# A change to a kernel

A Trainium2 kernel in raw Bass. Each change is traced through the code before it is run; then its result is given, and at the end why.

## The inputs

The reference program's inputs, by name, type and shape:

~~~text
x: float32 [8, 100, 512]
ctx_1024: float32 [8, 722, 512]
L0_xattn_Wq: float32 [512, 512]
L0_xattn_bq: float32 [512]
L0_xattn_Wk: float32 [512, 512]
L0_xattn_bk: float32 [512]
L0_xattn_Wv: float32 [512, 512]
L0_xattn_bv: float32 [512]
L0_xattn_Wo: float32 [512, 512]
L0_xattn_bo: float32 [512]
L0_ffn_theta: float32 [512, 512]
L0_ffn_phi: float32 [512, 512]
L0_ffn_theta_noise: float32 [512, 512]
L0_ffn_phi_noise: float32 [512, 512]
~~~

## The kernel

This version passes the check below. Parts that the changes do not touch are left out, as marked.

~~~python
from contextlib import ExitStack
import concourse.bass as bass
from concourse import mybir
F32 = mybir.dt.float32
BF16 = mybir.dt.bfloat16
F16 = mybir.dt.float16
I32 = mybir.dt.int32
ALU = mybir.AluOpType
ACT = mybir.ActivationFunctionType
AX = mybir.AxisListType.X
AXY = mybir.AxisListType.XY
P = 128
# ... lines 13 to 22 stand in the diff
SUM_TOL = 1e-5
# ... lines 24 to 30 stand in the diff
    for _ in range(lead):
        next(w, None)
    for _ in a:
        for _ in range(every):
            next(w, None)
    for _ in w:
        pass
def build_kernel(nc, x, ctx_in, Wq, bq, Wk, bk, Wv, bv, Wo, bo, theta, phi, theta_noise, phi_noise, out):
    B, L, D = x.shape
    N = 722
    H = 16
    DH = D // H
    DC = D // P
    G = H // DC
    HH = H // 2
    NH = 2 * B
    NP = CK * KC
    HALF = N // 2
    SCALE = float(DH) ** -0.5
    NCAND = 8 * PIECES
    cuts = [N * i // PIECES for i in range(PIECES + 1)]
    assert D == DC * P and tuple(ctx_in.shape[2:]) == (KC, DC, CK)
    PHASES = range(-1, NH + 2)
    def units_of(i):
        return [(i, 0, HH)] if i < NH - 1 else [(i, 0, G), (i + 1, G, HH)]
# ... lines 56 to 98 left out
    with es:
        def sb(name, shape, dt=F32):
            return es.enter_context(nc.sbuf_tensor(name, shape, dt))
        def sem(name):
            return es.enter_context(nc.semaphore(name))
        wq, wo = sb("wq", [P, DC, D]), sb("wo", [P, DC, D])
        wk2, wv2 = sb("wk2", [P, 2, DC, D], F16), sb("wv2", [P, 2, DC, D], F16)
        wcos, wsin = sb("wcos", [P, DC, D]), sb("wsin", [P, DC, D])
        ctx_f = sb("ctx_f", [P, 3, DC, CK])
        ctx2 = sb("ctx2", [P, 2, DC, NP], F16)
        k_f = sb("k_f", [P, 2, HALF])
        ks = sb("ks", [P, 2, 2, N], F16)
        kst = sb("kst", [P, 3, HH, NP], F16)
        qn = sb("qn", [L, H, 3 * DH], F16)
        qst = sb("qst", [P, 2, H, L], F16)
        tt = sb("tt", [L, HH, 3], F16)
        t_rest = sb("t_rest", [L, 2, HH])
        v = sb("v", [P, 3, KC, D // 2])
        S = sb("S", [P, H, N])
        pT = sb("pT", [P, 3, 2, G * L])
        aT = sb("aT", [P, DC, L])
        xT = x2T = sb("xT", [P, DC, L])
        ident = sb("ident", [P, P])
        ident16 = sb("ident16", [P, L], F16)
        ones = sb("ones", [L, 1])
        bk_c, bv_c = sb("bk_c", [P, DC]), sb("bv_c", [P, DC])
# ... lines 125 to 129 left out
        q_f, x2n = sq[:, 0, :], sq[:, 1, :]
        cand = sb("cand", [L, HH, NCAND])
        dif, over = sb("dif", [L, HH, NCAND]), sb("over", [L, HH, NCAND], BF16)
        fold = sb("fold", [L, HH, 2 + NCAND // 2], BF16)
        tau = sb("tau", [L, 2, HH])
        f_sum, step_t, n_over, n_now = (sb(n, [L, HH]) for n in ("f_sum", "step_t", "n_over", "n_now"))
        zero, minus = sb("zero", [L, 1]), sb("minus", [L, 1])
        order_c, code, ranked = (sb(n, [1, HH]) for n in ("order_c", "code", "ranked"))
        ranked_i = sb("ranked_i", [1, HH], I32)
        again, againT = sb("again", [P, 32]), sb("againT", [P, 32])
        again_m = sb("again_m", [1, P // 32])
# ... lines 141 to 146 stand in the diff
        mask_row = over[:, :, :].rearrange("p g n -> p (g n)")[:, 0:N]
        s_flat = S[:, :, :].rearrange("p h n -> p (h n)")
        wk_f = s_flat[:, 0:DC * D].rearrange("p (c n) -> p c n", c=DC)
        wv_f = s_flat[:, HH * N:HH * N + DC * D].rearrange("p (c n) -> p c n", c=DC)
        v_flat = v[:, :, :, :].rearrange("p a k n -> p (a k n)")
        noise_c = v_flat[:, 0:DC * D].rearrange("p (c n) -> p c n", c=DC)
        ctx_first = s_flat[:, DC * D:DC * D + 3 * DC * CK].rearrange("p (k c n) -> p k c n", k=3, c=DC)
        noise_s = s_flat[:, HH * N + DC * D:HH * N + 2 * DC * D].rearrange("p (c n) -> p c n", c=DC)
        bq_r = att[0:1, :]
        turns = pT[:, :, :, :].rearrange("p a c n -> p (a c n)")[:, 0:DC * D].rearrange("p (c n) -> p c n", c=DC)
        ring2 = es.enter_context(nc.psum_tensor("ring2", [P, 2, 2, 512], F32))
        ring1 = es.enter_context(nc.psum_tensor("ring1", [P, 3, 512], F32))
        mix_bank = es.enter_context(nc.psum_tensor("mix_bank", [P, 512], F32))
        mix_ps, flag_ps = mix_bank[:, 0:L], mix_bank[0:1, P:P + HH]
        in_xq, in_xr, in_bias, in_bo = (sem(n) for n in ("in_xq", "in_xr", "in_bias", "in_bo"))
        in_ctx = [sem(f"in_ctx{n}") for n in range(3)]
        in_first = [sem(f"in_first{n}") for n in range(3)]
        kst_in = [sem(f"kst_in{n}") for n in range(2)]
# ... lines 165 to 173 stand in the diff
        mix_done, aT_ready = sem("mix_done"), sem("aT_ready")
        tau_ready, flag_ready, flag_sum, verified, tau_step, tau_split = (
            sem(n) for n in ("tau_ready", "flag_ready", "flag_sum", "verified", "tau_step", "tau_split"))
        step, fix, check_step = sem("step"), sem("fix"), sem("check_step")
        ln1_stat, ln1_sd, xn_ready = sem("ln1_stat"), sem("ln1_sd"), sem("xn_ready")
        ln2_stat, ln2_sd, x2n_ready = sem("ln2_stat"), sem("ln2_sd"), sem("x2n_ready")
        res_ready, x1_ready, sqsum_ready, root_ready, y_ready = (
            sem(n) for n in ("res_ready", "x1_ready", "sqsum_ready", "root_ready", "y_ready"))
        def seen1(key):
            return one[key] + 1
# ... lines 184 to 189 left out
        def _(sp):
            def weight(dst, src, done):
                sp.dma_start(dst, src.rearrange("(c p) n -> p c n", p=P)).then_inc(done, 16)
            def load_ctx(b, kc):
                n = KC * b + kc
                if 3 <= n < KC:
                    sp.dma_start(ctx_first[:, n - 3, :, :], ctx_in[b, :, kc, :, :]).then_inc(in_first[n - 3], 16)
                    return
                if n >= KC:
                    sp.wait_ge(ctx_lo_ready, n - 2 if n >= KC + 3 else n - 5)
                sp.dma_start(ctx_f[:, n % 3, :, :], ctx_in[b, :, kc, :, :]).then_inc(in_ctx[n % 3], 16)
            def load_xq(b):
                if b > 0:
                    sp.wait_ge(one_read, seen1(("xT", b - 1)))
                sp.dma_start(xq[:, :], x[b, :, :]).then_inc(in_xq, 16)
            def load_xr(b):
                if b > 0:
                    sp.wait_ge(x1_ready, b)
                sp.dma_start(xr[:, :], x[b, :, :]).then_inc(in_xr, 16)
            def stack_k(b, m):
                half = 2 * b + m // 2
                n = DC * b + m
                if half >= 3:
                    sp.wait_ge(two_full, two["st", half - 3, 1, KC // 2 - 1] + 1)
                sp.wait_ge(one_read, seen1(("k", b, m, 1)))
                for j in range(G):
                    rows, head = slice(DH * j, DH * (j + 1)), G * (m % 2) + j
                    for at in (0, 2 * DH):
                        sp.dma_start(kst[at:at + DH, half % 3, head, 0:N], ks[rows, n % 2, 0, :]).then_inc(kst_in[n % 2], 16)
                sp.wait_ge(k_lo_ready, k_use[b, m, 1] + 1)
                for j in range(G):
                    rows, head = slice(DH * j, DH * (j + 1)), G * (m % 2) + j
                    sp.dma_start(kst[DH:2 * DH, half % 3, head, 0:N], ks[rows, n % 2, 1, :]).then_inc(kst_in[n % 2], 16)
            def store(b):
                sp.wait_ge(y_ready, b + 1)
                sp.dma_start(out[b, :, :], att[:, :]).then_inc(stored, 16)
# ... lines 226 to 228 left out
            sp.dma_start(bq_r, bq.rearrange("(a n) -> a n", a=1)).then_inc(in_bias, 16)
            for dst, src in ((bk_c, bk), (bv_c, bv)):
                sp.dma_start(dst[:, :], src.rearrange("(m p) -> p m", p=P),
                             allow_slow_non_contiguous=True).then_inc(in_bias, 16)
            weight(wcos[:, :, :], theta, in_angle[0])
            weight(noise_c, theta_noise, in_angle[0])
            weight(wsin[:, :, :], phi, in_angle[1])
            weight(noise_s, phi_noise, in_angle[1])
            weight(wv_f, Wv, in_wv)
            stack_k(0, 0)
# ... lines 239 to 244 stand in the diff
                load_ctx(1, kc)
            for i in range(NH + 2):
# ... lines 247 to 270 left out
            sp.wait_ge(stored, 16 * B)
        @block.gpsimd
        def _(pool):
            pool.memset(ident[:, :], 0.0).then_inc(pool_const, 1)
            pool.wait_ge(pool_const, 1)
            pool.affine_select(out=ident[:, :], in_=ident[:, :], compare_op=ALU.not_equal, fill=1.0,
                               base=0, pattern=[[-1, P]], channel_multiplier=1).then_inc(pool_const, 1)
            pool.wait_ge(pool_const, 2)
            pool.tensor_scalar(ident16[:, :], ident[:, 0:L], 1.0, None, ALU.mult).then_inc(pool_const, 1)
            pool.wait_ge(pool_const, 3)
            pool.memset(ones[:, :], 1.0).then_inc(pool_const, 1)
            pool.wait_ge(pool_const, 4)
            pool.memset(one16[:, :], 1.0 / W_SCALE).then_inc(pool_const, 1)
# ... lines 284 to 292 stand in the diff
                pool.wait_ge(ctx_hi_ready, n + 1)
                pool.tensor_tensor(ctx2[:, 1, :, at], ctx_f[:, n % 3, :, :], ctx2[:, 0, :, at],
                                   ALU.subtract).then_inc(ctx_lo_ready, 1)
                pool.wait_ge(ctx_lo_ready, n + 1)
            def low_k(b, m, half):
                n, u = DC * b + m, k_use[b, m, half]
                at = slice(HALF * half, HALF * (half + 1))
                pool.wait_ge(one_read, seen1(("k", b, m, half)))
                pool.tensor_tensor(ks[:, n % 2, 1, at], k_f[:, u % 2, :], ks[:, n % 2, 0, at],
                                   ALU.subtract).then_inc(k_lo_ready, 1)
                pool.wait_ge(k_lo_ready, u + 1)
            def low_q(b):
                pool.wait_ge(one_read, seen1(("q", b)))
                pool.tensor_tensor(qn[:, :, 2 * DH:3 * DH], q_f.rearrange("p (h d) -> p h d", h=H),
                                   qn[:, :, 0:DH], ALU.subtract).then_inc(q_lo_ready, 1)
                pool.wait_ge(q_lo_ready, b + 1)
            def residual(b):
# ... lines 310 to 312 left out
                pool.tensor_tensor(xr[:, :], xr[:, :], bo_b[:, :], ALU.add).then_inc(res_ready, 1)
                pool.wait_ge(res_ready, b + 1)
            def attended_x(b):
                pool.wait_ge(one_read, seen1(("o", b)))
                if b > 0:
                    pool.wait_ge(y_ready, b)
                pool.tensor_tensor(x1[:, :], att[:, :], xr[:, :], ALU.add).then_inc(x1_ready, 1)
                pool.wait_ge(x1_ready, b + 1)
            def sum_squares(b):
                pool.wait_ge(one_read, seen1(("ffn", b, 1)))
                pool.tensor_tensor(sq[:, 1, :], sq[:, 0, :], sq[:, 1, :], ALU.add).then_inc(sqsum_ready, 1)
                pool.wait_ge(sqsum_ready, b + 1)
            def y_of(b):
                pool.wait_ge(root_ready, b + 1)
                pool.tensor_tensor(att[:, :], x1[:, :], sq[:, 0, :], ALU.add).then_inc(y_ready, 1)
                pool.wait_ge(y_ready, b + 1)
            def split_tau(i, u, lo, hi):
# ... lines 330 to 334 left out
                pool.tensor_scalar(value, tau[:, i % 2, lo:hi], -1.0 / T_SCALE, None, ALU.mult).then_inc(tau_step, 1)
                pool.wait_ge(tau_step, n + 1)
                pool.tensor_scalar(parts[:, :, 0], value, 1.0, None, ALU.mult).then_inc(tau_step, 1)
                pool.wait_ge(tau_step, n + 2)
                pool.tensor_tensor(rest, value, parts[:, :, 0], ALU.subtract).then_inc(tau_step, 1)
                pool.wait_ge(tau_step, n + 3)
                pool.tensor_scalar(parts[:, :, 1], rest, 1.0, None, ALU.mult).then_inc(tau_step, 1)
                pool.wait_ge(tau_step, n + 4)
                pool.tensor_tensor(parts[:, :, 2], rest, parts[:, :, 1], ALU.subtract).then_inc(tau_step, 1)
                pool.wait_ge(tau_step, n + 5)
                pool.sem_inc(tau_split, 1)
            pool.wait_ge(in_bias, 48)
            pool.tensor_scalar(bq_r, bq_r, W_SCALE, None, ALU.mult).then_inc(bq_ready, 1)
            pool.wait_ge(bq_ready, 1)
            pool.tensor_scalar(bq2[:, 0, :], bq_r, 1.0, None, ALU.mult).then_inc(bq_ready, 1)
            pool.wait_ge(bq_ready, 2)
            pool.tensor_tensor(bq2[:, 1, :], bq_r, bq2[:, 0, :], ALU.subtract).then_inc(bq_ready, 1)
            pool.wait_ge(bq_ready, 3)
            for i in PHASES:
                b, odd = divmod(i, 2)
                attended = 0 <= i - 1 < NH
                if odd:
# ... lines 357 to 360 left out
                        for unit in units_of(i - 1):
                            split_tau(i - 1, *unit)
# ... lines 363 to 371 stand in the diff
                    if b < B:
                        low_k(b, 2, 0)
# ... lines 374 to 377 left out
                    if 0 <= b - 2 < B:
                        y_of(b - 2)
# ... lines 380 to 387 stand in the diff
                    if b > 0:
                        residual(b - 1)
# ... lines 390 to 392 left out
        def _(pe):
            def slot1(key):
                n = one[key]
                if n >= 3:
                    pe.wait_ge(one_read, n - 2)
# ... lines 398 to 403 left out
            def three_terms(psum, lhs, w, done):
                for c in range(DC):
                    for n, (i, j) in enumerate(((0, 0), (0, 1), (1, 0))):
# ... lines 407 to 410 left out
                    yield
            def k_of(b, m, half):
                if m == 0 and b == 0 and half == 0:
                    pe.wait_ge(split_ready, 1)
                pe.wait_ge(ctx_lo_ready, KC * b + KC // 2 * (half + 1))
                psum = slot1(("k", b, m, half))[:, 0:HALF]
                yield from three_terms(psum, lambda c, i: wk2[:, i, c, m * P:(m + 1) * P],
                                       lambda c, j: ctx2[:, j, c, half * HALF:(half + 1) * HALF], one_full)
            def v_of(b, kc):
                if b == 0 and kc == 0:
                    pe.wait_ge(split_ready, 2)
                psum = slot1(("v", b, kc))[0:CK, :]
                yield from three_terms(psum, lambda c, i: ctx2[:, i, c, kc * CK:(kc + 1) * CK],
# ... lines 424 to 433 left out
            def q_of(b):
                if b == 0:
                    pe.wait_ge(in_wq, 16)
                    pe.wait_ge(bq_ready, 3)
                pe.wait_ge(one_read, seen1(("xT", b)))
# ... lines 439 to 455 left out
            def ffn_of(b):
# ... lines 457 to 459 left out
                if b == 0:
                    pe.wait_ge(ffn_w, 2)
                pe.wait_ge(one_read, seen1(("x2T", b)))
# ... lines 463 to 469 left out
            def sum_flags(i, u, lo, hi):
                pe.wait_ge(flag_ready, u + 1)
                if i > 0:
                    pe.wait_ge(aT_ready, 2 * i + lo // G)
# ... lines 474 to 476 left out
            def scores(i, heads):
                b, part = divmod(i, 2)
                for h in heads:
                    if h % G == 0:
                        n = DC * b + 2 * part + h // G
                        pe.wait_ge(kst_in[n % 2], 16 * 3 * G * (n // 2 + 1))
# ... lines 483 to 485 left out
                    for half in range(2):
                        last = nc.tensor.matmul(psum[0:L, half, 0:HALF], qst[0:3 * DH, b % 2, HH * part + h, :],
                                                kst[0:3 * DH, i % 3, h, half * HALF:(half + 1) * HALF],
                                                start=True, stop=True)
                    last.then_inc(two_full, 1)
                    yield
            def transpose_q(b):
                pe.wait_ge(q_lo_ready, b + 1)
                for part in range(2):
                    psum = slot2(("qT", b, part))
                    for h in range(HH):
                        last = nc.tensor.matmul(psum[0:3 * DH, h // G, (h % G) * L:(h % G + 1) * L],
                                                qn[:, HH * part + h, :], ident16[0:L, :], start=True, stop=True)
                    last.then_inc(two_full, 1)
                    yield
            def mix(i, g, c2):
                if c2 == 0:
                    pe.wait_ge(aT_ready, 2 * i + g)
                if g == 0 and i % 2 == 0:
                    pe.wait_ge(one_read, seen1(("v", i // 2, 2 * c2 + 1)))
                pe.wait_ge(two_read, seen2(("st", i, g, c2)))
                for c in range(2):
                    kc = 2 * c2 + c
                    for j in range(G):
                        last = nc.tensor.matmul(mix_ps[DH * j:DH * (j + 1), :],
                                                v[0:CK, i % 3, kc, DH * (G * g + j):DH * (G * g + j + 1)],
                                                pT[0:CK, st_unit(i, g, c2) % 3, c, j * L:(j + 1) * L],
                                                start=(kc == 0), stop=(kc == KC - 1))
                last.then_inc(mix_done, 1)
            def attend(i, u, lo, hi):
# ... lines 516 to 523 stand in the diff
                                            ident16[0:L, :], start=True, stop=True)
                last.then_inc(two_full, 1)
                yield
                pe.wait_ge(two_read, seen2(("tau", u)))
                before = None
                for g in range(lo // G, hi // G):
                    for c2 in range(KC // 2):
                        psum = slot2(("st", i, g, c2))
                        for c in range(2):
                            kc = 2 * c2 + c
                            for j in range(G):
                                last = nc.tensor.matmul(psum[0:CK, c, j * L:(j + 1) * L],
                                                        kst[0:99, i % 3, G * g + j, kc * CK:(kc + 1) * CK],
                                                        qst[0:99, b % 2, HH * part + G * g + j, :],
                                                        start=True, stop=True)
                        last.then_inc(two_full, 1)
                        yield
                        if before:
                            mix(*before)
                            yield
                        before = (i, g, c2)
                mix(*before)
                yield
            def chain(*parts):
                for part in parts:
                    yield from part
            def run(steps, n):
                for _ in range(n):
                    next(steps, None)
            pe.wait_ge(pool_const, 6)
            for i in PHASES:
# ... lines 555 to 557 left out
                heads = scores(i + 1, range(HH)) if scored else iter(())
# ... lines 559 to 600 left out
        def _(act):
# ... lines 602 to 609 left out
            def k_of(b, m, half):
# ... lines 611 to 613 left out
                if n >= 2 and half == 0:
                    act.wait_ge(kst_in[n % 2], 16 * 3 * G * (n // 2))
                nc.scalar.activation(ks[:, n % 2, 0, at], src, ACT.Identity, bias=bk_c[:, m:m + 1],
                                     scale=1.0 / W_SCALE)
                if u >= 2:
                    act.wait_ge(k_lo_ready, u - 1)
                nc.scalar.activation(k_f[:, u % 2, :], src, ACT.Identity, bias=bk_c[:, m:m + 1],
                                     scale=1.0 / W_SCALE).then_inc(one_read, 1)
            def v_of(b, kc):
# ... lines 623 to 625 left out
                if kc == 0 and b == 0:
                    act.wait_ge(angle_step, 1)
                for part in range(2):
                    evicted = copy(v[0:CK, (2 * b + part) % 3, kc, :], src[0:CK, D // 2 * part:D // 2 * (part + 1)],
                                   scale=1.0 / W_SCALE)
# ... lines 631 to 636 stand in the diff
                    act.wait_ge(in_first[n - 3], 16)
                    src = ctx_first[:, n - 3, :, :]
                else:
# ... lines 640 to 642 left out
            def xT_of(b):
                copy(xT[:, :, :], full1(("xT", b))[:, 0:DC * L].rearrange("p (m l) -> p m l", m=DC))\
                    .then_inc(one_read, 1)
            def q_of(b):
# ... lines 647 to 651 left out
                heads = src.rearrange("p (h d) -> p h d", h=H)
                copy(qn[:, :, 0:DH], heads, scale=SCALE)
                copy(qn[:, :, DH:2 * DH], heads, scale=SCALE)
                copy(q_f, src, scale=SCALE).then_inc(one_read, 1)
            def qT_of(b):
                for part in range(2):
                    src = full2(("qT", b, part))[0:3 * DH, :, 0:G * L]
                    if b >= 2 and part == 0:
                        act.wait_ge(two_full, two["st", 2 * (b - 2) + 1, 1, KC // 2 - 1] + 1)
                    dst = qst[0:3 * DH, b % 2, HH * part:HH * (part + 1), :]
                    copy(dst.rearrange("p (a j) l -> p a (j l)", a=2), src).then_inc(two_read, 1)
            def o_of(b):
# ... lines 664 to 666 left out
                copy(att[:, :], src).then_inc(one_read, 1)
            def ln_sd(b, mv, sd, stat, done):
                act.wait_ge(stat, b + 1)
                nc.scalar.activation(sd[:, 0:1], mv[:, 1:2], ACT.Sqrt, bias=eps_t[:, :]).then_inc(done, 1)
            def x2T_of(b):
                copy(x2T[:, :, :], full1(("x2T", b))[:, 0:DC * L].rearrange("p (m l) -> p m l", m=DC))\
                    .then_inc(one_read, 1)
            def square(b, n):
                src = full1(("ffn", b, n))[0:L, :]
                if n == 0:
                    act.wait_ge(q_lo_ready, min(b + 3, B))
                if b > 0:
                    act.wait_ge(y_ready, b)
                nc.scalar.activation(sq[:, n, :], src, ACT.Square).then_inc(one_read, 1)
            def root(b):
                act.wait_ge(sqsum_ready, b + 1)
                nc.scalar.activation(sq[:, 0, :], sq[:, 1, :], ACT.Sqrt).then_inc(root_ready, 1)
# ... lines 684 to 690 stand in the diff
                     src[0:L, :, 0:HALF]).then_inc(two_read, 1)
            def mixed(i, g):
                act.wait_ge(mix_done, KC // 2 * (2 * i + g + 1))
                m = 2 * (i % 2) + g
                nc.scalar.activation(aT[:, m, :], mix_ps, ACT.Identity, bias=bv_c[:, m:m + 1]).then_inc(aT_ready, 1)
            def attend(i):
                b, part = divmod(i, 2)
                for u, lo, hi in units_of(i):
                    groups = slice(lo // G, hi // G)
                    src = full2(("tau", u))[96:99, groups, 0:G * L]
# ... lines 701 to 707 stand in the diff
                            n = st_unit(i, g, c2)
                            src = full2(("st", i, g, c2))[0:CK, :, 0:G * L]
# ... lines 710 to 712 left out
                            yield
                            if g == 1 and c2 == 0 and lo == 0:
                                mixed(i, 0)
                    mixed(i, hi // G - 1)
                yield
            def run(steps, n):
                for _ in range(n):
# ... lines 720 to 726 stand in the diff
            act.wait_ge(in_bias, 48)
            for i in PHASES:
# ... lines 729 to 731 left out
                if odd:
# ... lines 733 to 741 left out
                        xT_of(b + 1)
                    run(units, 2)
# ... lines 744 to 749 stand in the diff
                    if 0 <= b - 1 < B:
                        x2T_of(b - 1)
# ... lines 752 to 757 left out
                    for h in range(HH):
                        if scored:
# ... lines 760 to 765 stand in the diff
                        k_of(b, 2, 1)
                        k_of(b, 3, 0)
# ... lines 768 to 781 left out
                    run(units, 2)
                    if 0 < b < B:
# ... lines 784 to 792 stand in the diff
                        if h in (3, 7) and b < B:
                            v_of(b, (4 if b > 0 else 1) + h // 4)
# ... lines 795 to 803 left out
        def _(dve):
# ... lines 805 to 807 left out
            def counted(ins):
                ins.then_inc(step, 1)
# ... lines 810 to 815 left out
            def normalise(b, src, mv, sd, dst, sd_done, ready):
                dve.wait_ge(sd_done, b + 1)
                n = counted(nc.vector.reciprocal(sd[:, 1:2], sd[:, 0:1]))
                after(n)
                nc.vector.tensor_scalar(dst, src[:, :], mv[:, 0:1], sd[:, 1:2],
                                        ALU.subtract, ALU.mult).then_inc(ready, 1)
# ... lines 822 to 832 left out
            def thresholds(i, u, lo, hi, found):
                t, heads = tau[:, i % 2, lo:hi], slice(lo, hi)
# ... lines 835 to 841 left out
                for turn, ranks in enumerate(RANKS):
                    E = PIECES * ranks
                    after(n)
                    n = counted(nc.vector.tensor_tensor(
                        dif[:, heads, 0:E].rearrange("p g (n r) -> p g n r", r=ranks), pieces[:, :, :, 0:ranks],
                        t4.broadcast_to([L, W, PIECES, ranks]), ALU.subtract))
                    after(n)
                    n_mask = counted(nc.vector.tensor_scalar(over[:, heads, 0:E], dif[:, heads, 0:E], 0.0, None, ALU.is_ge))
                    n_dif = counted(nc.vector.tensor_scalar(dif[:, heads, 0:E], dif[:, heads, 0:E], 0.0, None, ALU.max))
                    after(n_mask)
                    n_fold = counted(nc.vector.tensor_tensor(fold[:, heads, 2:2 + E // 2], over[:, heads, 0:E // 2],
                                                             over[:, heads, E // 2:E], ALU.add))
                    after(n_dif)
                    counted(nc.vector.reduce_sum(f_sum[:, heads], dif[:, heads, 0:E], AX))
                    after(n_fold)
                    n_count = counted(nc.vector.reduce_sum(n_over[:, heads], fold[:, heads, 0:2 + E // 2], AX))
                    after(n_count)
                    n = counted(nc.vector.reciprocal(step_t[:, heads], n_over[:, heads]))
                    after(n)
                    n = counted(nc.vector.scalar_tensor_tensor(step_t[:, heads], f_sum[:, heads], -1.0, step_t[:, heads],
                                                               ALU.add, ALU.mult))
                    after(n)
                    last = nc.vector.scalar_tensor_tensor(t, step_t[:, heads], STRETCH[turn], t, ALU.mult, ALU.add)
# ... lines 865 to 868 left out
                marks = over[:, heads, :].rearrange("p g (n r) -> p g n r", r=8)
                counted(nc.vector.tensor_tensor(marks[:, :, :, 7:8], pieces[:, :, :, 7:8],
                                                t4.broadcast_to([L, W, PIECES, 1]), ALU.is_lt))
                n = counted(nc.vector.tensor_tensor(marks[:, :, :, 0:7], pieces[:, :, :, 0:7],
                                                    t4.broadcast_to([L, W, PIECES, 7]), ALU.is_ge))
                after(n)
                n = counted(nc.vector.tensor_tensor(fold[:, heads, 2:2 + NCAND // 2], over[:, heads, 0:NCAND // 2],
                                                    over[:, heads, NCAND // 2:NCAND], ALU.add))
                after(n)
                n = counted(nc.vector.reduce_sum(n_now[:, heads], fold[:, heads, :], AX))
# ... lines 879 to 912 stand in the diff
                row = S[0:L, bass.ds(number - 1 + HH * (i % 2), 1), :].rearrange("p a n -> p (a n)")
                dve.sem_clear(fix)
# ... lines 915 to 932 stand in the diff
                dve.wait_ge(fix, 1)
                nc.vector.tensor_scalar(tt[:, lo:hi, 0], t_rest[:, 0, lo:hi], 1.0, None, ALU.mult).then_inc(fix, 1)
                dve.wait_ge(fix, 2)
                nc.vector.tensor_tensor(t_rest[:, 1, lo:hi], t_rest[:, 0, lo:hi], tt[:, lo:hi, 0], ALU.subtract).then_inc(fix, 1)
                dve.wait_ge(fix, 3)
                nc.vector.tensor_scalar(tt[:, lo:hi, 1], t_rest[:, 1, lo:hi], 1.0, None, ALU.mult).then_inc(fix, 1)
                dve.wait_ge(fix, 4)
                nc.vector.tensor_tensor(tt[:, lo:hi, 2], t_rest[:, 1, lo:hi], tt[:, lo:hi, 1], ALU.subtract).then_inc(fix, 1)
                dve.wait_ge(fix, 5)
            def settle(i, u, lo, hi):
                dve.sem_clear(check_step)
                if hi - lo < HH:
                    nc.vector.memset(code[:, :], 0.0).then_inc(check_step, 1)
                    dve.wait_ge(check_step, 1)
                    dve.sem_clear(check_step)
                dve.wait_ge(flag_sum, u + 1)
                nc.vector.scalar_tensor_tensor(code[:, lo:hi], flag_ps[:, lo:hi], 0.5, order_c[:, lo:hi],
                                               ALU.is_gt, ALU.mult).then_inc(check_step, 1)
                dve.wait_ge(check_step, 1)
                nc.vector.max(ranked[:, :], code[:, :]).then_inc(check_step, 1)
                dve.wait_ge(check_step, 2)
# ... lines 954 to 970 stand in the diff
                dve.wait_ge(res_ready, B)
                dve.wait_ge(y_ready, B - 1)
                nc.vector.tensor_tensor(x1[:, :], ring1[0:L, one[key] % 3, :], xr[:, :], ALU.add).then_inc(x1_ready, 1)
                dve.wait_ge(x1_ready, B)
                dve.sem_inc(one_read, 1)
            def last_y():
                dve.wait_ge(one_read, seen1(("ffn", B - 1, 1)))
                nc.vector.tensor_tensor(sq[:, 1, :], sq[:, 0, :], sq[:, 1, :], ALU.add).then_inc(sqsum_ready, 1)
                dve.wait_ge(root_ready, B)
                dve.wait_ge(stored, 16 * (B - 1))
                nc.vector.tensor_tensor(att[:, :], x1[:, :], sq[:, 0, :], ALU.add).then_inc(y_ready, 1)
            def ln2_stats(b):
                dve.wait_ge(x1_ready, b + 1)
                stats(b, x1, st2, mv2, ln2_stat)
            def ln2_apply(b):
# ... lines 986 to 1007 stand in the diff
                dve.wait_ge(ctx_hi_ready, kc + 1)
                nc.vector.tensor_tensor(ctx2[:, 1, :, at], src, ctx2[:, 0, :, at], ALU.subtract).then_inc(ctx_lo_ready, 1)
            def split_weight(n, w2, w_f, loaded):
                dve.wait_ge(loaded, 16)
                nc.vector.tensor_scalar(w2[:, 0, :, :], w_f, W_SCALE, None, ALU.mult).then_inc(weight_step, 1)
                dve.wait_ge(weight_step, n + 1)
# ... lines 1014 to 1019 stand in the diff
            n = [counted(nc.vector.memset(again[:, :], 0.0)), counted(nc.vector.memset(zero[:, :], 0.0)),
                 counted(nc.vector.memset(fold[:, :, 0:2], TINY))][-1]
            after(n)
            ln1_stats(0)
            ln1_apply(0)
# ... lines 1025 to 1034 stand in the diff
                for h in range(HH):
                    found = maxes(i, h)
                    if i == NH - 1:
                        if h == 0:
                            ln2_stats(b - 1)
                        if h == 1:
                            settle(i - 1, *units_of(i - 1)[0])
# ... lines 1042 to 1048 stand in the diff
                        settle(i - 1, *units_of(i - 1)[0])
                    if h == 4 and odd and b >= 1:
                        ln2_stats(b - 1)
                    if h == 6 and odd and b >= 1:
                        ln2_apply(b - 1)
# ... lines 1054 to 1063 stand in the diff
            ln2_apply(B - 1)
            last_y()
_INS = ["x", "ctx_1024", "L0_xattn_Wq", "L0_xattn_bq", "L0_xattn_Wk", "L0_xattn_bk", "L0_xattn_Wv", "L0_xattn_bv",
        "L0_xattn_Wo", "L0_xattn_bo", "L0_ffn_theta", "L0_ffn_phi", "L0_ffn_theta_noise", "L0_ffn_phi_noise"]
def kernel(**inputs):
# ... lines 1069 to 1073 left out
    for name in _INS:
        a = np.asarray(inputs[name])
        if name == "ctx_1024":
            a = np.pad(a, ((0, 0), (0, CK * KC - a.shape[1]), (0, 0)))
            a = a.reshape(a.shape[0], KC, CK, -1, P).transpose(0, 4, 1, 3, 2)
# ... lines 1079 to 1085 left out
~~~

## The check

Each version is built for the chip and then run in the instruction-level simulator with its race detector on. The run must end, and the outputs must be finite and agree with the reference within bounds. A version can fail by a data race, a semaphore race, a deadlock, NaN or inf, wrong values, a read of memory that it has not written, or a refusal by the build. The simulator fills memory that was never written with NaN and refuses most reads of bytes that still belong to an earlier tile.

## Change 1, to the kernel above

~~~diff
--- before.py
+++ after.py
@@ -13,10 +13,8 @@
 CK = 121
 KC = 6
 TWO_PI = 6.283185307179586
-TWO_PI_HI = 6.28125
-TWO_PI_LO = TWO_PI - TWO_PI_HI
 ROUND = 1.5 * 2.0 ** 23
-PI_BELOW = 3.1415925
+TWO_PI_BELOW = 6.283185
 W_SCALE = 64.0
 T_SCALE = 4.0
 LN_EPS = 1e-5
@@ -24,7 +22,7 @@
 PIECES = 16
 RANKS = (2, 4, 6, 7)
 STRETCH = (1.15, 1.1, 1.0, 1.0)
-ROUNDS_MORE = 7
+ROUNDS_MORE = 14
 TINY = 2.0 ** -20
 SCRATCH = 2048
 def weave(a, w, every, lead=0):
@@ -141,6 +139,7 @@
         again_i = sb("again_i", [1, 1], I32)
         count, inv_count, new_sum, delta = (sb(n, [L, 1]) for n in ("count", "inv_count", "new_sum", "delta"))
         eps_t = sb("eps_t", [L, 1])
+        round_up, round_down = sb("round_up", [P, 1]), sb("round_down", [P, 1])
         st1, mv1, sd1 = sb("st1", [L, 6]), sb("mv1", [L, 2]), sb("sd1", [L, 2])
         st2, mv2, sd2 = sb("st2", [L, 6]), sb("mv2", [L, 2]), sb("sd2", [L, 2])
         relu_row = dif[:, :, :].rearrange("p g n -> p (g n)")[:, 0:N]
@@ -165,9 +164,10 @@
         in_wk, in_wq, in_wv, in_wo = (sem(n) for n in ("in_wk", "in_wq", "in_wv", "in_wo"))
         in_angle = [sem("in_theta"), sem("in_phi")]
         stored = sem("stored")
-        pool_const, dve_const, bq_ready, four_ready = (sem(n) for n in ("pool_const", "dve_const", "bq_ready", "four_ready"))
-        split_ready, weight_step, angle_step, angle_ready, ffn_w = (
-            sem(n) for n in ("split_ready", "weight_step", "angle_step", "angle_ready", "ffn_w"))
+        pool_const, dve_const, bq_ready, four_ready, four_in = (
+            sem(n) for n in ("pool_const", "dve_const", "bq_ready", "four_ready", "four_in"))
+        split_ready, weight_step, angle_step, turn_step, ffn_w = (
+            sem(n) for n in ("split_ready", "weight_step", "angle_step", "turn_step", "ffn_w"))
         two_full, two_read, one_full, one_read = (sem(n) for n in ("two_full", "two_read", "one_full", "one_read"))
         ctx_hi_ready, ctx_lo_ready, k_lo_ready, q_lo_ready = (
             sem(n) for n in ("ctx_hi_ready", "ctx_lo_ready", "k_lo_ready", "q_lo_ready"))
@@ -239,6 +239,9 @@
             stack_k(0, 1)
             load_xq(1)
             load_xr(0)
+            sp.wait_ge(four_ready, 1)
+            for n in (1, 2):
+                sp.dma_start(kst[96:99, n, :, :], kst[96:99, 0, :, :]).then_inc(four_in, 16)
             sp.dma_start(bo_b[:, :], bo.rearrange("(a n) -> a n", a=1).broadcast_to([L, D])).then_inc(in_bo, 16)
             weight(wo[:, :, :], Wo, in_wo)
             for kc in range(3):
@@ -284,9 +287,9 @@
             pool.wait_ge(pool_const, 5)
             pool.memset(kst[0:96, :, :, N:NP], 0.0).then_inc(pool_const, 1)
             pool.wait_ge(pool_const, 6)
-            def fours(n):
-                pool.memset(kst[96:99, n, :, :], T_SCALE).then_inc(four_ready, 1)
-                pool.wait_ge(four_ready, n + 1)
+            def fours():
+                pool.memset(kst[96:99, 0, :, :], T_SCALE).then_inc(four_ready, 1)
+                pool.wait_ge(four_ready, 1)
             def low_ctx(b, kc):
                 n = KC * b + kc
                 at = slice(CK * kc, CK * (kc + 1))
@@ -363,9 +366,10 @@
                     if b + 1 < B:
                         low_k(b + 1, 0, 1)
                         low_k(b + 1, 1, 1)
-                        low_q(b + 1)
-                    if i < 2:
-                        fours(i + 1)
+                        if b + 1 > 0:
+                            low_q(b + 1)
+                    if b < 0:
+                        fours()
                     if 0 <= b - 1 < B - 1:
                         sum_squares(b - 1)
                 else:
@@ -380,8 +384,6 @@
                     if b < B:
                         low_k(b, 3, 0)
                         low_k(b, 3, 1)
-                    if i < 2:
-                        fours(i + 1)
                     if b + 1 < B:
                         for kc in range(KC):
                             low_ctx(b + 1, kc)
@@ -516,8 +518,10 @@
                 b, part = divmod(i, 2)
                 pe.wait_ge(tau_split, u + 1)
                 pe.wait_ge(verified, u + 1)
-                if i < 3:
-                    pe.wait_ge(four_ready, i + 1)
+                if i == 0:
+                    pe.wait_ge(four_ready, 1)
+                if i == 1:
+                    pe.wait_ge(four_in, 32)
                 psum = slot2(("tau", u))
                 for h in range(lo, hi):
                     last = nc.tensor.matmul(psum[96:99, h // G, (h % G) * L:(h % G + 1) * L], tt[:, h, :],
@@ -631,6 +635,12 @@
                 evicted.then_inc(one_read, 1)
                 if b + 1 < B:
                     high_ctx(b + 1, kc)
+            def whole_turns(i, w):
+                act.wait_ge(angle_step, (1, 3)[i])
+                nc.scalar.activation(turns, w[:, :, :], ACT.Identity, bias=round_up[:, :],
+                                     scale=1.0 / TWO_PI).then_inc(turn_step, 1)
+                act.wait_ge(turn_step, 2 * i + 1)
+                nc.scalar.activation(turns, turns, ACT.Identity, bias=round_down[:, :]).then_inc(turn_step, 1)
             def high_ctx(b, kc):
                 n = KC * b + kc
                 if 3 <= n < KC:
@@ -684,7 +694,7 @@
             def score(i, h):
                 src = full2(("s", i, h))
                 if h == 0 and i == 1:
-                    act.wait_ge(angle_step, 7)
+                    act.wait_ge(angle_step, 2)
                 if h == 0 and i >= 2:
                     act.wait_ge(verified, i - 1)
                 copy(S[0:L, HH * (i % 2) + h, :].rearrange("p (a n) -> p a n", a=2),
@@ -701,7 +711,7 @@
                     dst = qst[96:99, b % 2, HH * part + lo:HH * part + hi, :]
                     copy(dst.rearrange("p (a j) l -> p a (j l)", a=(hi - lo) // G), src).then_inc(two_read, 1)
                     if i == 0:
-                        act.wait_ge(angle_ready, 1)
+                        act.wait_ge(angle_step, 4)
                     yield
                     for g in range(lo // G, hi // G):
                         for c2 in range(KC // 2):
@@ -720,7 +730,7 @@
                     next(steps, None)
             for dst, src, done in ((wk_f, Wk, in_wk), (wq[:, :, :], Wq, in_wq)):
                 act.dma_start(dst, src.rearrange("(c p) n -> p c n", p=P)).then_inc(done, 16)
-            act.wait_ge(dve_const, 1)
+            act.wait_ge(dve_const, 3)
             ln_sd(0, mv1, sd1, ln1_stat, ln1_sd)
             for kc in range(KC):
                 high_ctx(0, kc)
@@ -744,6 +754,8 @@
                     if 0 <= b - 1 < B:
                         ln_sd(b - 1, mv2, sd2, ln2_stat, ln2_sd)
                     run(units, 1)
+                    if b < 0:
+                        whole_turns(0, wcos)
                     if b + 1 < B:
                         q_of(b + 1)
                     run(units, 1)
@@ -760,6 +772,8 @@
                             score(i + 1, h)
                         if h == 3 and 0 <= b - 1 < B:
                             square(b - 1, 1)
+                    if b < 0:
+                        whole_turns(1, wsin)
                 else:
                     if b < B:
                         k_of(b, 2, 0)
@@ -784,9 +798,8 @@
                         v_of(b, 3)
                     run(units, 1)
                     if i == 2:
-                        for n, w in enumerate((wcos, wsin)):
-                            act.wait_ge(angle_ready, n + 1)
-                            nc.scalar.activation(w[:, :, :], w[:, :, :], ACT.Sin).then_inc(ffn_w, 1)
+                        for w in (wcos, wsin):
+                            nc.scalar.activation(w[:, :, :], w[:, :, :], ACT.Sin, scale=TWO_PI_BELOW).then_inc(ffn_w, 1)
                     for h in range(HH):
                         if scored:
                             score(i + 1, h)
@@ -879,34 +892,34 @@
                 after(n)
                 nc.vector.scalar_tensor_tensor(n_now[:, heads], n_now[:, heads], -float(PIECES), n_over[:, heads],
                                                ALU.add, ALU.min).then_inc(flag_ready, 1)
-            def newton(p, t, n, total):
-                nc.vector.tensor_scalar(mask_row, p, 0.0, None, ALU.is_gt, ALU.add,
-                                        accum_out=count[:, :]).then_inc(fix, 1)
-                dve.wait_ge(fix, n + 1)
-                nc.vector.reciprocal(inv_count[:, :], count[:, :]).then_inc(fix, 1)
-                dve.wait_ge(fix, n + 2)
-                nc.vector.scalar_tensor_tensor(delta[:, :], total, -1.0, inv_count[:, :],
-                                               ALU.add, ALU.mult).then_inc(fix, 1)
-                dve.wait_ge(fix, n + 3)
-                nc.vector.tensor_scalar(delta[:, :], delta[:, :], 0.0, None, ALU.max).then_inc(fix, 1)
-                dve.wait_ge(fix, n + 4)
-                nc.vector.tensor_tensor(t, t, delta[:, :], ALU.add).then_inc(fix, 1)
-                nc.vector.scalar_tensor_tensor(p, p, delta[:, :], zero[:, :].broadcast_to([L, N]),
-                                               ALU.subtract, ALU.max, accum_out=new_sum[:, :]).then_inc(fix, 1)
-                dve.wait_ge(fix, n + 6)
-                return n + 6
-            def unfinished(n):
+            def two_steps(t):
+                with dve.Fori(0, 2) as _:
+                    dve.sem_clear(fix)
+                    nc.vector.tensor_scalar(mask_row, relu_row, 0.0, None, ALU.is_gt, ALU.add,
+                                            accum_out=count[:, :]).then_inc(fix, 1)
+                    dve.wait_ge(fix, 1)
+                    nc.vector.reciprocal(inv_count[:, :], count[:, :]).then_inc(fix, 1)
+                    dve.wait_ge(fix, 2)
+                    nc.vector.scalar_tensor_tensor(delta[:, :], new_sum[:, :], -1.0, inv_count[:, :],
+                                                   ALU.add, ALU.mult).then_inc(fix, 1)
+                    dve.wait_ge(fix, 3)
+                    nc.vector.tensor_scalar(delta[:, :], delta[:, :], 0.0, None, ALU.max).then_inc(fix, 1)
+                    dve.wait_ge(fix, 4)
+                    nc.vector.tensor_tensor(t, t, delta[:, :], ALU.add).then_inc(fix, 1)
+                    nc.vector.scalar_tensor_tensor(relu_row, relu_row, delta[:, :], zero[:, :].broadcast_to([L, N]),
+                                                   ALU.subtract, ALU.max, accum_out=new_sum[:, :]).then_inc(fix, 1)
+                    dve.wait_ge(fix, 6)
+            def test_sums():
+                dve.sem_clear(fix)
                 nc.vector.tensor_scalar(again[0:L, 0:1], new_sum[:, :], 1.0 + SUM_TOL, None, ALU.is_gt).then_inc(fix, 1)
-                dve.wait_ge(fix, n + 1)
+                dve.wait_ge(fix, 1)
                 nc.vector.transpose(againT[:, :], again[:, :]).then_inc(fix, 1)
-                dve.wait_ge(fix, n + 2)
+                dve.wait_ge(fix, 2)
                 for q in range(P // 32):
                     nc.vector.reduce_max(again_m[0:1, q:q + 1], againT[32 * q:32 * q + 1, :], AX).then_inc(fix, 1)
-                n += 2 + P // 32
-                dve.wait_ge(fix, n)
+                dve.wait_ge(fix, 2 + P // 32)
                 nc.vector.reduce_max(again_i[:, :], again_m[:, :], AX).then_inc(fix, 1)
-                dve.wait_ge(fix, n + 1)
-                return dve.value_load(again_i[0:1, 0:1], min_val=0, max_val=1)
+                dve.wait_ge(fix, 3 + P // 32)
             def refine(i, number):
                 number = nc.s_assert_within(number, 1, HH, skip_runtime_bounds_check_because="inside If(number > 0)")
                 t = tau[:, i % 2, bass.ds(number - 1, 1)]
@@ -915,18 +928,15 @@
                 nc.vector.scalar_tensor_tensor(relu_row, row, t, zero[:, :].broadcast_to([L, N]),
                                                ALU.subtract, ALU.max, accum_out=new_sum[:, :]).then_inc(fix, 1)
                 dve.wait_ge(fix, 1)
-                n = newton(relu_row, t, 1, new_sum[:, :])
-                n = newton(relu_row, t, n, new_sum[:, :])
-                with dve.If(unfinished(n) > 0):
+                two_steps(t)
+                test_sums()
+                left = dve.value_load(again_i[0:1, 0:1], min_val=0, max_val=1)
+                with dve.If(left > 0):
                     with dve.Fori(0, ROUNDS_MORE) as _:
                         more = dve.value_load(again_i[0:1, 0:1], min_val=0, max_val=1)
                         with dve.If(more > 0):
-                            dve.sem_clear(fix)
-                            n = newton(relu_row, t, 0, new_sum[:, :])
-                            n = newton(relu_row, t, n, new_sum[:, :])
-                            n = newton(relu_row, t, n, new_sum[:, :])
-                            n = newton(relu_row, t, n, new_sum[:, :])
-                            unfinished(n)
+                            two_steps(t)
+                            test_sums()
             def split_again(i, lo, hi):
                 dve.sem_clear(fix)
                 nc.vector.tensor_scalar(t_rest[:, 0, lo:hi], tau[:, i % 2, lo:hi], -1.0 / T_SCALE, None, ALU.mult).then_inc(fix, 1)
@@ -954,17 +964,19 @@
                 nc.vector.tensor_copy(ranked_i[:, :], ranked[:, :]).then_inc(check_step, 1)
                 dve.wait_ge(check_step, 3)
                 first = dve.value_load(ranked_i[0:1, 0:1], min_val=0, max_val=HH)
+                with dve.If(first < 1):
+                    dve.sem_inc(verified, 1)
                 with dve.If(first > 0):
                     dve.wait_ge(tau_split, u + 1)
-                    refine(i, first)
-                    second = dve.value_load(ranked_i[0:1, 1:2], min_val=0, max_val=HH)
-                    with dve.If(second > 0):
-                        with dve.Fori(1, HH) as k:
-                            number = dve.value_load(ranked_i[0:1, bass.ds(k, 1)], min_val=0, max_val=HH)
-                            with dve.If(number > 0):
-                                refine(i, number)
+                    with dve.Fori(0, HH // 2) as pair:
+                        leading = dve.value_load(ranked_i[0:1, bass.ds(2 * pair, 1)], min_val=0, max_val=HH)
+                        with dve.If(leading > 0):
+                            with dve.Fori(0, 2) as k:
+                                number = dve.value_load(ranked_i[0:1, bass.ds(2 * pair + k, 1)], min_val=0, max_val=HH)
+                                with dve.If(number > 0):
+                                    refine(i, number)
                     split_again(i, lo, hi)
-                dve.sem_inc(verified, 1)
+                    dve.sem_inc(verified, 1)
             def last_x1():
                 key = ("o", B - 1)
                 dve.wait_ge(one_full, one[key] + 1)
@@ -986,22 +998,21 @@
                 if b > 0:
                     dve.wait_ge(root_ready, b)
                 normalise(b, x1, mv2, sd2, x2n, ln2_sd, x2n_ready)
-            def angles(i, w, noise, shift):
-                n = [6 * i]
-                def link(ins):
-                    ins.then_inc(angle_step, 1)
-                    n[0] += 1
-                    dve.wait_ge(angle_step, n[0])
+            def link(ins, n):
+                ins.then_inc(angle_step, 1)
+                dve.wait_ge(angle_step, n)
+            def add_noise(i, w, noise, shift):
                 dve.wait_ge(in_angle[i], 32)
-                link(nc.vector.scalar_tensor_tensor(w[:, :, :], w[:, :, :], shift, noise, ALU.add, ALU.add))
-                yield
-                link(nc.vector.tensor_scalar(turns, w[:, :, :], 1.0 / TWO_PI, ROUND, ALU.mult, ALU.add))
-                link(nc.vector.tensor_scalar(turns, turns, ROUND, None, ALU.subtract))
-                link(nc.vector.scalar_tensor_tensor(w[:, :, :], turns, -TWO_PI_HI, w[:, :, :], ALU.mult, ALU.add))
-                link(nc.vector.scalar_tensor_tensor(w[:, :, :], turns, -TWO_PI_LO, w[:, :, :], ALU.mult, ALU.add))
-                link(nc.vector.tensor_scalar(w[:, :, :], w[:, :, :], PI_BELOW, -PI_BELOW, ALU.min, ALU.max))
-                dve.sem_inc(angle_ready, 1)
-                yield
+                link(nc.vector.scalar_tensor_tensor(w[:, :, :], w[:, :, :], shift, noise, ALU.add, ALU.add), i + 1)
+            def part_turns(i, w):
+                dve.wait_ge(turn_step, 2 * i + 2)
+                link(nc.vector.scalar_tensor_tensor(w[:, :, :], w[:, :, :], 1.0 / TWO_PI, turns,
+                                                    ALU.mult, ALU.subtract), i + 3)
+            def low_q():
+                dve.wait_ge(one_read, seen1(("q", 0)))
+                heads = qn[:, :, :]
+                nc.vector.tensor_tensor(heads[:, :, 2 * DH:3 * DH], q_f.rearrange("p (h d) -> p h d", h=H),
+                                        heads[:, :, 0:DH], ALU.subtract).then_inc(q_lo_ready, 1)
             def low_ctx(kc):
                 at = slice(CK * kc, CK * (kc + 1))
                 src = ctx_f[:, kc, :, :] if kc < 3 else ctx_first[:, kc - 3, :, :]
@@ -1014,6 +1025,8 @@
                 nc.vector.scalar_tensor_tensor(w2[:, 1, :, :], w_f, W_SCALE, w2[:, 0, :, :],
                                                ALU.mult, ALU.subtract).then_inc(split_ready, 1)
             nc.vector.memset(eps_t[:, :], LN_EPS).then_inc(dve_const, 1)
+            nc.vector.memset(round_up[:, :], ROUND).then_inc(dve_const, 1)
+            nc.vector.memset(round_down[:, :], -ROUND).then_inc(dve_const, 1)
             nc.vector.memset(minus[:, :], -1.0).then_inc(dve_const, 1)
             for h in range(HH):
                 counted(nc.vector.memset(order_c[:, h:h + 1], h + 1.0))
@@ -1025,10 +1038,10 @@
             split_weight(0, wk2, wk_f, in_wk)
             for kc in range(KC):
                 low_ctx(kc)
-            cosine, sine = angles(0, wcos, noise_c, TWO_PI / 4), angles(1, wsin, noise_s, 0.0)
-            next(cosine)
-            next(cosine)
-            next(sine)
+            add_noise(0, wcos, noise_c, TWO_PI / 4)
+            add_noise(1, wsin, noise_s, 0.0)
+            part_turns(0, wcos)
+            low_q()
             split_weight(1, wv2, wv_f, in_wv)
             for i in range(NH):
                 b, odd = divmod(i, 2)
@@ -1042,7 +1055,7 @@
                         if h == G - 1:
                             ln2_apply(b - 1)
                             thresholds(i, *units_of(i)[0], found)
-                        if h == 5:
+                        if h == G:
                             settle(i, *units_of(i)[0])
                         continue
                     if h == 3 and i > 0:
@@ -1054,10 +1067,10 @@
                     if h == 4 and not odd and b + 1 < B:
                         ln1_stats(b + 1)
                 thresholds(i, *units_of(i)[-1], found)
+                if i == 0:
+                    part_turns(1, wsin)
                 if not odd and b + 1 < B:
                     ln1_apply(b + 1)
-                if i == 0:
-                    next(sine)
             settle(NH - 1, *units_of(NH - 1)[1])
             last_x1()
             ln2_stats(B - 1)
~~~

### Trace

1. Hunks in order.
- Constants: TWO_PI_BELOW replaces the hi/lo pair; ROUNDS_MORE 7→14.
- New `round_up`, `round_down` [P,1].
- Semaphores: `four_in` and `turn_step` added, `angle_ready` dropped.
- SP: waits `four_ready`, then copies `kst[96:99, 0]` to slots 1 and 2.
- Pool: one `fours()`, and no `low_q(0)`.
- PE `attend`: waits `four_ready` 1 at i=0, `four_in` 32 at i=1.
- ACT: `whole_turns`; `angle_step` waits 2 and 4; `dve_const` 3; Sin with a scale.
- DVE: `two_steps`/`test_sums`, the pair loop, `verified` inside two Ifs, `add_noise`/`part_turns`/`low_q`, and a settle moved from h=5 to h=G.

2. Space: the two new columns hold 4 bytes per partition each. Lines 125 to 129 are not printed, so no total can be formed; the growth is tiny.

3. `dve_const`: DVE writes eps_t, round_up, round_down, minus, each with one increment. ACT waits 3. The Trainium skill's PSUM page calls the VectorE queue strict FIFO, and the first three increments belong to the three tensors ACT needs. Does a reader of `minus` rely on the old value 2? No printed wait does so, and `flag_ready` comes much later from the same DVE.

4. `angle_step` by hand: `add_noise(0)` gives 1, `add_noise(1)` 2, `part_turns(0)` 3, `part_turns(1)` 4. Each `link` waits for its own number, so one increment at most is outstanding. `turn_step`: `whole_turns(0)` gives 1 and 2, `whole_turns(1)` 3 and 4. ACT waits 1, then 3 between its two activations; DVE waits 2, then 4. No number can be reached by a different increment.

5. Bytes of `turns` (an alias of pT). ACT writes them after `angle_step` 1, DVE reads them after `turn_step` 2. ACT's second fill waits `(1, 3)[1]` = 3, which is the completion of the first DVE read. The second read completes at 4. ACT's first store of probabilities sits behind `act.wait_ge(angle_step, 4)` for i=0. Write-after-read is closed both times.

6. Bytes of wcos and wsin. ACT reads wcos after 1; DVE overwrites it after `turn_step` 2. wsin gets its noise at 2 and ACT reads it after 3. The Sin at i=2 lost its two waits; are they still implied? ACT executed the wait for 4 in `attend(0)`, whose unit runs in phase 1, ahead of phase 2 in ACT's program. Value 4 covers both rewrites.

7. Noise aliases. noise_c lies in v; `v_of(0, 0)` still waits 1, the read of noise_c. noise_s lies in S from head 8; `score(1, 0)` now waits 2, the read of noise_s. The old 7 was likewise the sine's noise addition, so nothing else was lost there: split_weight(1) already stood after it. wv_f is covered by split_ready 2, PE's v_of and ACT's eviction, subject to the omitted order.

8. Arithmetic. ACT forms `x/2π + 1.5·2^23`, which rounds to an integer, and subtracts the constant exactly. DVE forms the rounded quotient minus that integer. Could this exceed 0.5? Half-integers are representable at ordinary sizes and rounding is monotone, so a quotient on one side cannot cross one; the result stays in [-0.5, 0.5]. The scale 6.283185 gives at most about 3.1415925, below π, and an angle error of a few 1e-7. Values hold.

9. Deadlock in phase -1. ACT's `whole_turns(0)` needs `add_noise(0)`, which follows split_weight(0) and low_ctx. Those need ln_sd, high_ctx and the load of Wk, all issued by ACT before its loop, and DMAs that SP issued before `stack_k(0, 0)`. Then `part_turns(0)` needs `turn_step` 2, and DVE's `low_q` needs ACT's `q_of(0)`, which follows directly. Does q depend on split_weight(1), now behind `low_q`? q_of waits in_wq, bq_ready and xT. Only v_of waits `split_ready` 2. The printed v evictions for b=0 (kc 1 and 2) are in phase 0; where v 0 falls is omitted. `whole_turns(1)` stands after the score loop and needs 3, which precedes `low_q`. No cycle appears in the printed lines.

10. `low_q` on DVE reads q_f and the high part of qn, both written by `q_of(0)` before the awaited `one_read`. It raises `q_lo_ready` to 1. Pool's `low_q(1)` raises it to 2; can that come first? It waits for ACT's `q_of(1)`, which follows the transposed-q eviction of batch 0, and PE's `transpose_q(0)` waits for 1. Pool's guard `b + 1 > 0` skips batch 0, so the total per batch is unchanged. Shapes are [L, H, DH] for all three operands, in SBUF and at partition 0.

11. Fours. Pool runs `fours()` only for b=-1, after four low_k calls, so `four_ready` ends at 1. SP issues two copies, 16 each. PE at i=0 needs slot 0 and waits 1; at i=1 it waits 32, the full sum of both, hence both landed; i=2 is behind it. The Trainium skill's DMA page says only the full count proves landing, and 32 is that. Rows 96 to 98 meet neither `stack_k` (rows 0 to 95) nor the pad memset `kst[0:96, ...]`. SP's wait precedes bo and wo, which neither low_k nor its producers need.

12. `fix`. In refine the clear is followed by one increment and a wait for 1. Each `two_steps` trip clears, counts 1, 2, 3, 4, then two more, and waits 6. The second trip clears at 6 with nothing pending. `test_sums` clears, counts 1, 2, then four reductions to 6, and 7, waiting 7. The load of `again_i` follows. split_again clears after that. First, middle and last trips are alike. new_sum enters the loop from refine's accumulator. Rounds: 14 × 2 equals 7 × 4 = 28 steps.

13. Pair loop: pair 0..3, k 0..1, index `2 * pair + k` 0..7 in an eight-wide row. ranked is descending, so a zero leading entry means the rest are zero. Every nonzero entry is refined once. The nesting is deeper; the builder's register budget is not stated.

14. `verified`: `first < 1` and `first > 0` are exclusive and cover 0 to 8, so each settle increments once, in the positive case after split_again waits `fix` 5. The count stays one per unit.

15. The last half's settle at h=4 comes after thresholds at h=3. It waits `flag_sum`, whose PE side needs aT of the previous half, released by settle(i-1) at h=1. No maxes for heads 5 to 7 feed that chain. refine's scratch in dif and over is free once `flag_ready` has fired; the second thresholds call rewrites its heads later.

16. Weighing: no certain fault was found. The riskiest new access is ACT's second fill of `turns`, closed by `act.wait_ge(angle_step, (1, 3)[i])`; next is DVE's wait on q ahead of split_weight(1), where the order of v 0 is not printed. The forecast is a pass, with small residual risk of a deadlock or a build limit.

Verdict before the run: it passes the check (chance of passing: 82 in 100).

### Result

The version passed the check. It also gave the right result on a Trainium2 chip.

## Why change 1 passed

A near version deadlocked:

~~~text
DeadlockException: Deadlock detected!
simulate(): machine quiescent with 19 timeline(s) still parked — deadlock:
  core 0 I-1954: parked on SemWait { wait: SyncWait { sync_type: semaphore, id: 122, ant_name: Some("four_ready"), wait_mode: sem_ge_imm, wait_value: Some(2), wait_reg: None }, receive_overhead_ns: 12 }
  core 0 I-212: parked on SemWait { wait: SyncWait { sync_type: semaphore, id: 134, ant_name: Some("ctx_lo_ready"), wait_mode: sem_ge_imm, wait_value: Some(14), wait_reg: None }, receive_overhead_ns: 0 }
[cut]
~~~

From that version to this one:

~~~diff
--- before.py
+++ after.py
@@ -519,6 +519,8 @@
                 pe.wait_ge(tau_split, u + 1)
                 pe.wait_ge(verified, u + 1)
-                if i < 3:
-                    pe.wait_ge(four_ready, i + 1)
+                if i == 0:
+                    pe.wait_ge(four_ready, 1)
+                if i == 1:
+                    pe.wait_ge(four_in, 32)
                 psum = slot2(("tau", u))
                 for h in range(lo, hi):
~~~

Slots 1 and 2 of the threshold rows are no longer filled by Pool. `fours()` increments `four_ready` once, for `kst[96:99, 0, :, :]`, and SP then copies those rows to slots 1 and 2, each copy adding 16 to `four_in`. So `four_ready` never passes 1.

The near version differs only in `attend`. It kept `if i < 3: pe.wait_ge(four_ready, i + 1)`, which at i=1 asks for 2. Its message shows I-1954 parked on `four_ready` with `wait_value: Some(2)`, an increment that no instruction supplies. The wait on `ctx_lo_ready` for 14 matches SP's `load_ctx` at n=16 (`n - 2`); it is likely a consequence, since the context split stops once PE stops.

This version waits for `four_ready` 1 at i=0 and `four_in` 32 at i=1. Two copies at 16 make 32, so the value is reachable. It also proves that both slots have landed: the Trainium skill's DMA page says only the full count does. Half i=2 reads slot 2 and comes later in PE's own program, behind the same wait.

The rule comes from the code: the total of a semaphore's increments must reach every value awaited on it. The message confirms it.

The trace in hindsight. Step 11 decided it: it counts `four_ready` to 1, `four_in` to 16 + 16 = 32, and covers i=2 by program order. No step's conclusion is false. Step 7 is loose in one place: `noise_s` begins `DC * D` columns past the start of head 8, where `wv_f` lies, so it does not start at head 8 itself; the wait it checks still stands ahead of every write to those heads. The final weighing names the second fill of `turns` as riskiest, whereas the near version broke at the wait that step 11 closes.

Step 6 (phase of `attend(0)` on ACT), step 9 (place of v 0) and step 10 (ACT's order of q and its transposed eviction) rested partly on left-out lines. The pass settles step 9's doubt about a cycle and step 13's about the build limit on nested loops; the chip run also gave right values.

To carry over. When a change replaces several increments of a semaphore by one and moves the remaining work to DMA copies, recount the largest value each remaining wait asks for. Check too that each consumer of a copied slot waits for the full sum of the copies' increments.
